# A change to a kernel

A Trainium2 kernel in Tile. Each change is traced through the code before it is run; then its result is given, and at the end why.

## The inputs

From the reference program:

~~~python
kernel_name = 'mk_recurrent_d1_jaxref_r4_19e06c'
def setup_inputs(seed: int=0):
    np.random.seed(seed)
    _w = jnp.asarray
    def _L0_attn_setup():
        import jax, jax.numpy as jnp
        import numpy as np
        EMBED_DIM = 256
        NUM_HEADS = 16
        CONTEXT = 250
        MAX_PERIOD = 10000.0
        HEAD_DIM = EMBED_DIM // NUM_HEADS
        def _apply_rope(q, k):
            B, H, T, D = q.shape
            ds = jnp.arange(D // 2, dtype=jnp.float32)
            freqs = jnp.exp(ds * (-np.log(MAX_PERIOD) * 2.0 / D))
            ts = jnp.arange(T, dtype=jnp.float32)
            ang = ts[:, None] * freqs[None, :]
            cos = jnp.cos(ang)
            sin = jnp.sin(ang)
            def rot(x):
                xr = x.reshape(B, H, T, D // 2, 2)
                xa, xb = (xr[..., 0], xr[..., 1])
                ya = xa * cos - xb * sin
                yb = xa * sin + xb * cos
                return jnp.stack([ya, yb], axis=-1).reshape(B, H, T, D)
            return (rot(q), rot(k))
        key = jax.random.key(seed)
        k1, k2, k3 = jax.random.split(key, 3)
        B, T = (2, 512)
        query = jax.random.normal(k1, (B, T, EMBED_DIM), jnp.float32)
        in_proj_w = jax.random.normal(k2, (3 * EMBED_DIM, EMBED_DIM), jnp.float32) * EMBED_DIM ** (-0.5)
        out_proj_w = jax.random.normal(k3, (EMBED_DIM, EMBED_DIM), jnp.float32) * EMBED_DIM ** (-0.5)
        return {'query': query, 'in_proj_w': in_proj_w, 'out_proj_w': out_proj_w}
    _L0_attn_in = _L0_attn_setup()
    def _L0_ffn_setup():
        import jax, jax.numpy as jnp
        import numpy as np
        import math
        D_IN = 256
        FEATURES = (1024, 1024, 256)
        BATCH, SEQ = (8, 512)
        def _conn_dense(kernel_bool, x):
            w = jnp.where(kernel_bool, jnp.float32(1.0), jnp.float32(-1.0))
            return x @ w
        key = jax.random.key(seed)
        kx, kk0, kk1, kk2 = jax.random.split(key, 4)
        x = jax.random.normal(kx, (BATCH, SEQ, D_IN), dtype=jnp.float32)
        k0 = jax.random.randint(kk0, (2 * D_IN, FEATURES[0]), 0, 2).astype(jnp.bool_)
        k1 = jax.random.randint(kk1, (FEATURES[0], FEATURES[1]), 0, 2).astype(jnp.bool_)
        k2 = jax.random.randint(kk2, (FEATURES[1], FEATURES[2]), 0, 2).astype(jnp.bool_)
        s0 = jnp.asarray(1.0 / math.sqrt(2 * D_IN), dtype=jnp.float32)
        s1 = jnp.asarray(1.0 / math.sqrt(FEATURES[0]), dtype=jnp.float32)
        s2 = jnp.asarray(1.0 / math.sqrt(FEATURES[1]), dtype=jnp.float32)
        return {'x': x, 'k0': k0, 'k1': k1, 'k2': k2, 's0': s0, 's1': s1, 's2': s2}
    _L0_ffn_in = _L0_ffn_setup()
    _d = {'L0_attn_query': _L0_attn_in['query'], 'L0_attn_in_proj_w': _L0_attn_in['in_proj_w'], 'L0_attn_out_proj_w': _L0_attn_in['out_proj_w'], 'L0_ffn_k0': _L0_ffn_in['k0'], 'L0_ffn_k1': _L0_ffn_in['k1'], 'L0_ffn_k2': _L0_ffn_in['k2'], 'L0_ffn_s0': _L0_ffn_in['s0'], 'L0_ffn_s1': _L0_ffn_in['s1'], 'L0_ffn_s2': _L0_ffn_in['s2']}
    _x0 = _d['L0_attn_query']
    _d['L0_attn_query'] = jax.random.normal(jax.random.fold_in(jax.random.key(seed), 1), (8, 512, 256), dtype=_x0.dtype)
    del _x0
    return _d
~~~

## The kernel

This version passes the check below.

~~~python
import heapq
import itertools
from contextlib import ExitStack
import concourse.bass as bass
import concourse.tile as tile
from concourse import mybir
from concourse.bass import ds, ts
from concourse.masks import make_identity
from concourse._compat import with_exitstack
F32 = mybir.dt.float32
F32R = mybir.dt.float32r
F16 = mybir.dt.float16
U8 = mybir.dt.uint8
AF = mybir.ActivationFunctionType
ALU = mybir.AluOpType
HEADS = 16
CONTEXT = 250
MAX_PERIOD = 10000.0
EPS = 1e-5
MASKED = -1e30
LEAST, MOST = 1e-20, 1e30
LEAST_VAR = 1e-11
X_SCALE, W1_SCALE = 2.0 ** 7, 2.0 ** -10
@with_exitstack
def tile_attention_times_gated_ffn(
    ctx: ExitStack,
    tc: tile.TileContext,
    x: bass.AP,
    w_qkv: bass.AP,
    w_o: bass.AP,
    k0: bass.AP,
    k1: bass.AP,
    k2: bass.AP,
    s: bass.AP,
    rope: bass.AP,
    out: bass.AP,
):
    nc = tc.nc
    P = 128
    B, T, E = x.shape
    H = HEADS
    D = E // H
    NT = T // P
    EC = E // P
    F0, F1 = k0.shape[1], k1.shape[1]
    NF0, NF1 = F0 // P, F1 // P
    SEEN = (CONTEXT + P) // 2 * 2
    WIN = 3 * P
    NG = H // 4
    assert CONTEXT <= 2 * P and D == 16 and EC == 2 and NT == 4 and NG == 4
    const = ctx.enter_context(tc.tile_pool(name="const", bufs=1))
    xpool = ctx.enter_context(tc.tile_pool(name="xpool", bufs=1))
    one = ctx.enter_context(tc.tile_pool(name="one", bufs=1))
    stacks = ctx.enter_context(tc.tile_pool(name="stacks", bufs=2))
    turned = ctx.enter_context(tc.tile_pool(name="turned", bufs=1))
    work = ctx.enter_context(tc.tile_pool(name="work", bufs=2))
    small = ctx.enter_context(tc.tile_pool(name="small", bufs=4))
    hpool = ctx.enter_context(tc.tile_pool(name="hpool", bufs=1))
    probs = ctx.enter_context(tc.tile_pool(name="probs", bufs=2))
    dram = ctx.enter_context(tc.tile_pool(name="dram", bufs=2, space=bass.MemoryType.DRAM))
    PSUM = bass.MemoryType.PSUM
    ps_s = ctx.enter_context(tc.tile_pool(name="ps_s", bufs=2, space=PSUM))
    ps_o = ctx.enter_context(tc.tile_pool(name="ps_o", bufs=1, space=PSUM))
    ps_m = ctx.enter_context(tc.tile_pool(name="ps_m", bufs=3, space=PSUM))
    xs = {}
    def load_x(b, t):
        xs[b, t] = xpool.tile([P, E], F32, tag=f"x{t}", name=f"x_{b}_{t}")
        queue = nc.scalar if b == 0 and t >= NT // 2 else nc.sync
        queue.dma_start(xs[b, t], x[b, ts(t, P), :])
    raw = ctx.enter_context(ExitStack())
    raw_pool = raw.enter_context(tc.tile_pool(name="raw", bufs=1))
    s_sb = const.tile([P, 5], F32, name="s_sb")
    first_half, second_half = s_sb[:, 3:4], s_sb[:, 4:5]
    wqkv_sb = const.tile([P, EC, 3 * E], F32, name="wqkv_sb")
    wo_sb = const.tile([P, EC, E], F32, name="wo_sb")
    rope_sb = const.tile([P, 2, T], F32, name="rope_sb")
    kb0 = raw_pool.tile([P, 2 * EC, F0], U8, name="kb0")
    kb1 = raw_pool.tile([P, NF0, F1], U8, name="kb1")
    kb2 = raw_pool.tile([P, NF1, E], U8, name="kb2")
    for t in range(NT):
        load_x(0, t)
    nc.scalar.dma_start(s_sb, s)
    nc.scalar.dma_start(wqkv_sb, w_qkv.rearrange("(c p) f -> p c f", p=P))
    nc.sync.dma_start(kb0, k0.rearrange("(c p) f -> p c f", p=P))
    nc.sync.dma_start(rope_sb, rope.rearrange("i p t -> p i t"))
    nc.scalar.dma_start(kb1, k1.rearrange("(c p) f -> p c f", p=P))
    nc.sync.dma_start(kb2, k2.rearrange("(c p) f -> p c f", p=P))
    nc.sync.dma_start(wo_sb, w_o.rearrange("(c p) f -> p c f", p=P))
    ident = const.tile([P, P], F32, name="ident")
    make_identity(nc, ident)
    ones = const.tile([P, NT], F32, name="ones")
    nc.gpsimd.memset(ones, 1.0)
    minus_half = const.tile([P, NT], F32, name="minus_half")
    nc.gpsimd.memset(minus_half, -0.5)
    v_pad = const.tile([P, NT, H // 2, 3, D], F32, name="v_pad")
    nc.gpsimd.memset(v_pad, 1.0)
    counts = const.tile([P, 3 * B], F32, name="counts")
    w0, w1, w2 = (
        {
            p: const.tile(shape, dt, name=f"w{i}{p}_sb")
            for p, dt in (("h", F16), ("l", F32R))
        }
        for i, shape in enumerate(([P, EC, F0], [P, NF0, F1], [P, NF1, E]))
    )
    sgn = const.tile([P, 3], F32, name="sgn")
    sgnx = const.tile([P, 1], F32, name="sgnx")
    sgn2 = const.tile([P, 3], F32, name="sgn2")
    sgnn = const.tile([P, 3], F32, name="sgnn")
    scales = const.tile([P, 2], F32, name="scales")
    def signs():
        nc.vector.tensor_scalar(sgn2, s_sb[:, 0:3], 0.0, None, ALU.is_gt)
        nc.vector.tensor_scalar(sgnn, s_sb[:, 0:3], 0.0, None, ALU.is_lt)
        nc.vector.tensor_tensor(sgn, sgn2, sgnn, ALU.subtract)
        nc.vector.tensor_scalar(sgnx, sgn[:, 0:1], X_SCALE, None, ALU.mult)
        nc.vector.tensor_scalar(sgn2, sgn, 2.0 * W1_SCALE, None, ALU.mult)
        nc.vector.tensor_scalar(sgnn, sgn, -W1_SCALE, None, ALU.mult)
    def make_w0(c):
        nc.vector.tensor_tensor(w0["h"][:, c], kb0[:, c], kb0[:, EC + c], ALU.subtract)
        nc.scalar.copy(w0["l"][:, c], w0["h"][:, c])
    def make_w1(f, p, engine):
        w, k = w1[p][:, :, ts(f, P)], kb1[:, :, ts(f, P)]
        if engine is nc.scalar:
            nc.scalar.activation(w, k, AF.Identity, bias=sgnn[:, 1:2], scale=sgn2[:, 1:2])
        else:
            engine.tensor_scalar(w, k, sgn2[:, 1:2], sgnn[:, 1:2], ALU.mult, ALU.add)
    def make_w2():
        for p in "hl":
            nc.gpsimd.tensor_scalar(w2[p], kb2, 2.0, -1.0, ALU.mult, ALU.add)
        mag = small.tile([P, 3], F32, tag="mag", name="mag")
        nc.vector.tensor_tensor(mag, s_sb[:, 0:3], sgn, ALU.mult)
        nc.vector.tensor_scalar(
            mag[:, 0:1], mag[:, 0:1], 8.0 / (X_SCALE * W1_SCALE), mag[:, 1:2],
            ALU.mult, ALU.mult,
        )
        nc.vector.tensor_tensor(scales[:, 0:1], mag[:, 0:1], s_sb[:, 2:3], ALU.mult)
        nc.vector.tensor_scalar(scales[:, 1:2], scales[:, 0:1], -1.0, None, ALU.mult)
    SEQ = 42.0
    L1, L2, L3 = 0.87, 3.45, 1.87
    states = {}
    def warm():
        pw = ps_m.tile([P, P], F32, tag="mm", name="warm")
        for n in range(16):
            nc.tensor.matmul(pw, ident, ident, start=(n == 0), stop=(n == 15))
    def run(pieces):
        clock, count_, due = 0.0, itertools.count(), []
        def follow(at, more):
            for delay, f in more if isinstance(more, list) else ():
                heapq.heappush(due, (at + delay, next(count_), f))
        for _, cost, f in sorted(pieces, key=lambda piece: piece[0]):
            while due and due[0][0] <= clock:
                at, _, g = heapq.heappop(due)
                follow(at, g())
            more = f()
            clock += cost
            follow(clock, more)
        while due:
            at, _, g = heapq.heappop(due)
            follow(at, g())
    def stats(b):
        st = states[b] = {}
        mv = small.tile([P, NT, 2], F32, tag="mv", name=f"mv_{b}")
        rstd = small.tile([P, NT], F32, tag="rstd", name=f"rstd_{b}")
        for t in range(NT):
            bn = small.tile([P, 6], F32, tag="bn", name=f"bn_{b}_{t}")
            nc.vector.bn_stats(bn, xs[b, t])
            nc.vector.bn_aggr(mv[:, t, :], bn)
        nc.vector.tensor_scalar(rstd, mv[:, :, 1], EPS, None, ALU.add)
        nc.gpsimd.tensor_tensor(rstd, rstd, minus_half, ALU.pow)
        nc.vector.scalar_tensor_tensor(
            mv[:, :, 1], mv[:, :, 1], LEAST_VAR, ones, ALU.is_ge, ALU.mult,
            accum_out=counts[:, 2 * B + b : 2 * B + b + 1],
        )
        st["mv"], st["rstd"] = mv, rstd
    def norm(b, t):
        st = states[b]
        xn = st["xn", t] = work.tile([P, E], F32, tag="xn", name=f"xn_{b}_{t}")
        nc.vector.tensor_scalar(
            xn, xs[b, t], st["mv"][:, t, 0:1], st["rstd"][:, t : t + 1],
            ALU.subtract, ALU.mult,
        )
    def turn_x(b, t, plain=False):
        st = states[b]
        xn = st.pop(("xn", t))
        if t == 0:
            st["xT"] = one.tile([P, EC, T], F32, tag="xT", name=f"xT_{b}")
            if plain:
                st["xp"] = one.tile([P, EC, T], F32, tag="xl", name=f"xp_{b}")
            else:
                for p, dt in (("h", F16), ("l", F32R)):
                    st["x" + p] = one.tile([P, EC, T], dt, tag="x" + p, name=f"x{p}_{b}")
        pt = ps_m.tile([P, EC, P], F32, tag="mm", name=f"xnT_ps_{b}_{t}")
        for c in range(EC):
            nc.tensor.transpose(pt[:, c, :], xn[:, ts(c, P)], ident)
        if plain:
            nc.vector.tensor_copy(st["xT"][:, :, ts(t, P)], pt)
            nc.scalar.mul(st["xp"][:, :, ts(t, P)], pt, sgnx)
            return
        hi, lo = (st["x" + p][:, :, ts(t, P)] for p in "hl")
        def parts_():
            xT = st["xT"][:, :, ts(t, P)]
            if b == 0:
                nc.scalar.copy(xT, pt)
            else:
                nc.vector.tensor_copy(xT, pt)
            nc.scalar.mul(hi, pt, sgnx)
        def low():
            nc.vector.scalar_tensor_tensor(lo, pt, sgnx, hi, ALU.mult, ALU.subtract)
        return [(0.0, parts_), (0.5, low)]
    def project_v(b, t):
        st = states[b]
        v = ps_m.tile([P, H // 2, 2, D], F32, tag="mm", name=f"v_ps_{b}_{t}")
        for c in range(EC):
            nc.tensor.matmul(
                v.rearrange("p n s d -> p (n s d)"),
                st["xT"][:, c, ts(t, P)],
                wqkv_sb[:, c, 2 * E :],
                start=(c == 0),
                stop=(c == EC - 1),
            )
        return [(0.0, lambda: nc.scalar.copy(v_pad[:, t, :, 0:3:2, :], v))]
    def project(b, what, part):
        st = states[b]
        col = E * "qk".index(what) + P * "ab".index(part)
        ps = ps_m.tile([P, T], F32, tag="mm", name=f"{what}{part}_ps_{b}")
        for c in range(EC):
            nc.tensor.matmul(
                ps, wqkv_sb[:, c, ds(col, P)], st["xT"][:, c, :],
                start=(c == 0), stop=(c == EC - 1),
            )
        m = turned.tile(
            [P, 2, T], F32, tag=f"m{part}", name=f"m_{what}{part}_{b}",
            bufs=2 if part == "a" else 1,
        )
        st[what, part] = m
        def times(i):
            nc.vector.tensor_tensor(
                m[:, i], ps, rope_sb[:, i if part == "a" else 1 - i], ALU.mult
            )
        def both():
            times(0)
            times(1)
            if part == "b":
                return [
                    (1.4, lambda: rotate(b, what)),
                    (4.0 if b else 7.0, lambda: split_hi(b, what)),
                    (5.1 if b else 8.2, lambda: split_lo(b, what)),
                ]
        return [(0.0, both)]
    def rotate(b, what):
        st = states[b]
        m, n = st[what, "a"], st.pop((what, "b"))
        for i, op in enumerate((ALU.subtract, ALU.add)):
            nc.gpsimd.tensor_tensor(m[:, i], m[:, i], n[:, i], op)
    def to_dram(b, what, part, tile_):
        st = states[b]
        for turn in range(2 if what == "q" else 1):
            if part == 0:
                st["dram", what, turn] = dram.tile(
                    [P, 4, T], F32, tag=f"{what}{turn}", name=f"d{what}{turn}_{b}"
                )
            nc.sync.dma_start(
                st["dram", what, turn][:, ds(2 * (part ^ turn), 2), :], tile_.bitcast(F32)
            )
    def split_hi(b, what):
        st = states[b]
        hi = st["hi"] = turned.tile([P, 2, T], F32R, tag="hi", name=f"{what}h_{b}")
        nc.scalar.copy(hi, st[what, "a"])
        to_dram(b, what, 0, hi)
    def split_lo(b, what):
        st = states[b]
        m = st.pop((what, "a"))
        lo = m.bitcast(F32R)
        nc.vector.tensor_tensor(lo, m, st["hi"].bitcast(F32), ALU.subtract)
        to_dram(b, what, 1, lo)
    def stack(b, g):
        st = states[b]
        for what in ("k0", "q0", "q1"):
            t = stacks.tile([P, T], F32R, tag=what, name=f"{what}_{b}_{g}")
            rows = st["dram", what[0], int(what[1])][32 * g : 32 * g + 32]
            nc.sync.dma_start(t.bitcast(F32), rows.rearrange("p n t -> (p n) t"))
            st[what, g] = t
    def prepare(b, plain=False):
        if b == 0:
            at = dict(stats=-40, norm=-38, x=-36, k=0, q=3, v=9.2)
            dx, dp, dv = 1.0, 1.5, 1.5
        else:
            at = dict(stats=9 if b > 1 else 12, norm=12.9, x=15, k=22, q=25, v=SEQ + 0.6)
            dx, dp, dv = 1.7, 1.5, 1.0
            at = {n: SEQ * (b - 1) + f for n, f in at.items()}
        out = [(at["stats"], 0, lambda: stats(b))]
        for t in range(NT):
            out += [
                (at["norm"] + dx * t, 0, lambda t=t: norm(b, t)),
                (at["x"] + dx * t, 0.25, lambda t=t: turn_x(b, t, plain)),
                (at["v"] + dv * t, 0.87, lambda t=t: project_v(b, t)),
            ]
        for what in "kq":
            out += [
                (at[what], 1.75, lambda w=what: project(b, w, "a")),
                (at[what] + dp, 1.75, lambda w=what: project(b, w, "b")),
            ]
        return out
    def layer(b, name, src, w, f, part=0, parts_=1, cols=slice(0, T)):
        st = states[b]
        nc_in = w["l"].shape[1]
        if f == 0 and part == 0 and cols.start == 0:
            for p, dt in (("h", F16), ("l", F32R)):
                st[name + p] = hpool.tile(
                    [P, NF0, T], dt, tag=f"{name}{p}", name=f"{name}{p}_{b}"
                )
        if part == 0:
            st["h"] = ps_m.tile([P, T], F32, tag="mm", name=f"h_ps_{b}_{f}")
        ph = st["h"][:, cols]
        of_both = [(p, c) for p in "hl" for c in range(nc_in)]
        n = len(of_both)
        for k in range(n * part // parts_, n * (part + 1) // parts_):
            p, c = of_both[k]
            nc.tensor.matmul(
                ph, w[p][:, c, ts(f, P)], st[src + p][:, c, cols],
                start=(k == 0), stop=(k == n - 1),
            )
        if part + 1 < parts_:
            return
        hi, lo = (st[name + p][:, f, cols] for p in "hl")
        def low():
            nc.vector.scalar_tensor_tensor(lo, ph, 0.0, hi, ALU.max, ALU.subtract)
        high = lambda: nc.scalar.activation(hi, ph, AF.Relu)
        return [(0.0, high), (0.6 if f + 1 < NF0 else 0.0, low)]
    def last(b, t, how):
        st = states[b]
        pz = ps_m.tile([P, E], F32, tag="mm", name=f"z_ps_{b}_{t}")
        if how == "at once":
            for c in range(NF1):
                nc.tensor.matmul(
                    pz, st["h2p"][:, c, ts(t, P)], w2["l"][:, c].bitcast(F32),
                    start=(c == 0), stop=(c == NF1 - 1),
                )
        else:
            for p in "hl":
                for c in range(NF1):
                    nc.tensor.matmul(
                        pz, st["h2" + p][:, c, ts(t, P)], w2[p][:, c],
                        start=(c == 0 and p == "h"), stop=(c == NF1 - 1 and p == "l"),
                    )
        gate = st["gate", t] = outs.tile([P, E], F32, tag=f"gate{t}", name=f"gate_{b}_{t}")
        if how == "final":
            den = denominator(b, t)
            def ends():
                nc.scalar.activation(den, pz, AF.Exp, scale=scales[:, 1:2])
                nc.vector.scalar_tensor_tensor(
                    gate, pz, scales[:, 0:1], st["att", t], ALU.mult, ALU.mult
                )
                return [(0.5, add)]
            def add():
                nc.scalar.activation(den, den, AF.Identity, bias=1.0)
                return [(0.4, final)]
            def final():
                nc.vector.reciprocal(den, den)
                nc.vector.tensor_tensor(gate, gate, den, ALU.mult)
                nc.vector.tensor_tensor(gate, gate, st["xr", t], ALU.add)
                nc.sync.dma_start(out[b, ts(t, P), :], gate)
            return [(0.0, ends)]
        def scale():
            nc.vector.tensor_scalar(gate, pz, scales[:, 0:1], None, ALU.mult)
            if how != "later":
                return [(0.5, lambda: gate_ready(b, t))]
        return [(0.0, scale)]
    def plain_ffn(b):
        st = states[b]
        for name, src, w in (("h1p", "xp", w0["l"]), ("h2p", "h1p", w1["l"])):
            h = st[name] = hpool.tile(
                [P, NF0, T], F32, tag=name[:2] + "l", name=f"{name}_{b}"
            )
            n = w.shape[1]
            for f in range(NF0):
                ps = ps_m.tile([P, T], F32, tag="mm", name=f"f_h_{b}_{f}")
                for c in range(n):
                    nc.tensor.matmul(
                        ps, w[:, c, ts(f, P)].bitcast(F32), st[src][:, c, :],
                        start=(c == 0), stop=(c == n - 1),
                    )
                nc.scalar.activation(h[:, f], ps, AF.Relu)
    def denominator(b, t):
        return work.tile([P, E], F32, tag="den", name=f"den_{b}_{t}")
    def gate_ready(b, t):
        st = states[b]
        gate, den = st["gate", t], denominator(b, t)
        nc.scalar.activation(den, gate, AF.Exp, scale=-1.0)
        def add():
            nc.gpsimd.tensor_scalar(den, den, 1.0, None, ALU.add)
            return [(0.9, invert_)]
        def invert_():
            nc.vector.reciprocal(den, den)
            return [(1.8, lambda: nc.gpsimd.tensor_tensor(gate, gate, den, ALU.mult))]
        return [(0.5, add)]
    HALF = NF1 * L2 / 2 + 2 * L3
    def last_at(b, t):
        if b + 1 < B:
            return SEQ * (b + 1) + 2 * L1 * (t + 1) + L3 * t
        half = t // 2
        return SEQ * b + NF0 * L1 + NT * L3 + HALF * (half + 1) - 2 * L3 + L3 * (t % 2)
    def late(b, t):
        if b + 1 == B:
            return SEQ * b + 40.0 + 0.9 * t
        return SEQ * (b + 1) + (31.0 + 3.5 * t if b + 2 < B else 18.0 + 2.5 * t)
    def finish_ffn(b, t, how):
        out = [(last_at(b, t), L3, lambda: last(b, t, how))]
        if how == "later":
            out.append((late(b, t) - 4.0, 0, lambda: gate_ready(b, t)))
        return out
    def ffn(b):
        now = SEQ * b + (NT * L3 if b == 0 else 0)
        out = []
        for f in range(NF0):
            out.append((now, L1, lambda f=f: layer(b, "h1", "x", w0, f)))
            now += L1
            if f % 2 and b > 0:
                now += L3
        if b + 1 == B:
            for half in range(2):
                cols = ts(half, T // 2)
                for f in range(NF1):
                    out.append((
                        now, L2 / 2,
                        lambda f=f, cols=cols: layer(b, "h2", "h1", w1, f, cols=cols),
                    ))
                    now += L2 / 2
                now += 2 * L3
            return out
        for f in range(NF1):
            for i in range(2):
                out.append(
                    (now, L2 / 2, lambda f=f, i=i: layer(b, "h2", "h1", w1, f, i, 2))
                )
                now += L2 / 2
        return out
    seen = [min(SEEN, T - j * P) for j in range(NT)]
    assert seen == [378, 378, 256, 128]
    cut = T - seen[0]
    whole_0, whole_1, whole_2, whole_3 = ((j, 0, n) for j, n in enumerate(seen))
    left_1, right_1 = (1, 0, cut), (1, cut, seen[1] - cut)
    steps = [
        [(0, *whole_0), (0, *left_1)],
        [(0, *right_1), (0, *whole_2)],
        [(0, *whole_3), (1, *whole_0)],
        [(1, *whole_1), (1, *whole_3)],
        [(1, *whole_2), (2, *whole_2)],
        [(2, *whole_0), (2, *left_1)],
        [(2, *right_1), (2, *whole_3), (3, *whole_3)],
        [(3, *whole_0), (3, *left_1)],
        [(3, *right_1), (3, *whole_2)],
    ]
    used = [[n for n, step_ in enumerate(steps) if g in {x[0] for x in step_}] for g in range(NG)]
    pending = []
    def once(f):
        calls = [f]
        return lambda: calls.pop()() if calls else None
    def scores(b, i):
        st = states[b]
        sc = [
            ps_s.tile([P, 2, T], F32, tag="sc", name=f"sc_{b}_{i}_{half}")
            for half in range(2)
        ]
        off = 0
        for g, j, first, n in steps[i]:
            for turn in range(2):
                for r in range(4):
                    row = slice(32 * r, 32 * r + 32)
                    nc.tensor.matmul(
                        sc[r // 2][:, r % 2, ds(off, n)],
                        st["k0", g][row, ts(j, P)],
                        st[f"q{turn}", g][row, ds(j * P + first, n)],
                        start=(turn == 0),
                        stop=(turn == 1),
                        skip_group_check=True,
                    )
            off += n
        return sc, off
    def exponentials(b, i, sc, n):
        p = probs.tile([P, 4, T], F32, tag="p", name=f"p_{b}_{i}")
        def exps():
            for half in range(2):
                nc.scalar.activation(
                    p[:, 2 * half : 2 * half + 2, :n], sc[half][:, :, :n], AF.Exp,
                    scale=D ** -0.5,
                )
            return [(1.8, masks)]
        masks = once(lambda: mask(i, p))
        return p, masks, once(exps)
    def mask(i, p):
        off = 0
        for g, j, first, n in steps[i]:
            if first == 0:
                block = p[:, :, ds(off, P)]
                nc.gpsimd.affine_select(
                    out=block, in_=block, compare_op=ALU.is_ge, fill=0.0,
                    base=0, pattern=[[0, 4], [1, P]], channel_multiplier=-1,
                )
            beyond = first + n - CONTEXT
            if beyond > 0:
                block = p[:, :, ds(off + n - beyond, beyond)]
                nc.gpsimd.affine_select(
                    out=block, in_=block, compare_op=ALU.is_ge,
                    fill=0.0, base=-1, pattern=[[0, 4], [-1, beyond]],
                    channel_multiplier=1,
                )
            off += n
    def v_columns(j, g, r):
        of_pair = v_pad[:, j, 4 * (g // 2) + r].rearrange("p three d -> p (three d)")
        return of_pair[:, ds(D * (g % 2), 2 * D)]
    over = []
    def values(b, i, p):
        st = states[b]
        blocks, off = [], 0
        for g, j, first, n in steps[i]:
            blocks.append((g, j, first, n, p, off))
            off += n
        g = over[0][0] if over else blocks[0][0]
        assert over or i == 0 or st["group"] == g or blocks[0][1:3] == (0, 0)
        now = [x for x in over + blocks if x[0] == g]
        now.sort(key=lambda x: x[1:3] != (0, 0))
        over[:] = [x for x in blocks if x[0] != g]
        if now[0][1:3] == (0, 0):
            st["po"] = ps_o.tile([P, T], F32, tag="po", name=f"po_{b}_{g}")
            st["group"] = g
        po = st["po"]
        done = i >= used[g][-1]
        for k, (_, j, first, n, p_, off) in enumerate(now):
            for r in range(4):
                nc.tensor.matmul(
                    po[32 * r : 32 * r + 32, ds(j * P + first, n)],
                    v_columns(j, g, r),
                    p_[:, r, ds(off, n)],
                    start=(j == 0),
                    stop=(done and k == len(now) - 1),
                    skip_group_check=True,
                )
        if done:
            return [(0.0, lambda: keep(b, g, po))]
    def keep(b, g, po):
        st = states[b]
        if g % 2 == 0:
            for name, rows in (("V", first_half), ("S", second_half)):
                tile_ = st["half", name] = outs.tile(
                    [P, T], F32, tag=f"{name}{g // 2}", name=f"{name}_{b}_{g}",
                    bufs=2 if name == "V" else 1,
                )
                nc.scalar.mul(tile_, po, rows)
        else:
            for name, rows in (("V", second_half), ("S", first_half)):
                tile_ = st[name, g // 2] = st.pop(("half", name))
                nc.vector.scalar_tensor_tensor(tile_, po, rows, tile_, ALU.mult, ALU.add)
    def flush():
        if pending:
            *before, of_step = pending.pop()
            for f in before:
                f()
            return values(*of_step)
    def step(b, i):
        sc, n = scores(b, i)
        had = len(pending)
        more = flush() or []
        p, masks, exps = exponentials(b, i, sc, n)
        pending.append((exps, masks, (b, i, p)))
        return [(-0.7 if had else 0.0, exps)] + more
    def attention(b, among):
        first, end = SEQ * b + (18.6 if b == 0 else 0.0), ends_at(b)
        inside = sorted((at, cost) for at, cost, _ in among if first <= at < end)
        whole = sum(cost for _, cost in inside)
        times, done = [], 0.0
        for at, cost in inside:
            if len(times) < len(steps) and done * len(steps) >= whole * len(times):
                times.append(at - 0.01)
            done += cost
        out = []
        for n in range(len(steps)):
            out.append((times[n], 1.7, lambda n=n: step(b, n)))
        for g in range(NG):
            at = times[used[g - 2][-1]] + 0.01 if g > 1 else first - (10.0 if b else 2.0)
            if b and g == 1:
                at = first + 0.01
            out.append((at, 0, lambda g=g: stack(b, g)))
        if b + 1 == B:
            out.append((end, 0.7, flush))
        return out
    def ends_at(b):
        return SEQ * b + (30.0 if b + 1 == B else SEQ)
    def invert(b, pair, n):
        part = states[b]["S", pair][:, ts(n, T // 4)]
        nc.vector.reciprocal(part, part)
    def divide(b, pair):
        st = states[b]
        V, S = st["V", pair], st["S", pair]
        R = turned.tile([P, 2, T], F32, tag="hi", name=f"R_{b}_{pair}")[:, 0]
        nc.vector.stream_shuffle(R, S, [(n + D) % 32 for n in range(32)])
        def product():
            nc.gpsimd.tensor_tensor(V, V, R, ALU.mult)
            nc.gpsimd.tensor_scalar(R, S, 1 / MOST, None, ALU.is_ge)
            return [(8.0 if b + 1 < B else 1.5, count)]
        def count():
            n = 2 * b + pair
            nc.vector.scalar_tensor_tensor(
                R, S, 1 / LEAST, R, ALU.is_le, ALU.mult, accum_out=counts[:, n : n + 1]
            )
        return [(2.0, product)]
    def project_o(b, t, final=False):
        st = states[b]
        pp = ps_m.tile([P, E], F32, tag="mm", name=f"att_ps_{b}_{t}")
        for c in range(EC):
            nc.tensor.matmul(
                pp, st["V", c][:, ts(t, P)], wo_sb[:, c, :],
                start=(c == 0), stop=(c == EC - 1),
            )
        xr = work.tile([P, E], F32, tag="xr", name=f"xr_{b}_{t}")
        nc.sync.dma_start(xr, x[b, ts(t, P), :])
        st["xr", t] = xr
        if final:
            att = st["att", t] = work.tile([P, E], F32, tag="xn", name=f"att_{b}_{t}")
            return [(0.0, lambda: nc.scalar.copy(att, pp))]
        def product():
            y = st["gate", t]
            nc.vector.tensor_tensor(y, pp, y, ALU.mult)
            return [(0.5, store)]
        def store():
            y = st.pop(("gate", t))
            nc.gpsimd.tensor_tensor(y, y, xr, ALU.add)
            nc.sync.dma_start(out[b, ts(t, P), :], y)
        return [(0.0, product)]
    def finish(b, final=False):
        out = []
        for t in range(NT):
            end = final and t >= NT // 2
            out.append((late(b, t), 0.87, lambda t=t, end=end: project_o(b, t, end)))
        return out
    def divisions(b):
        out = []
        for pair in range(2):
            if b + 1 < B:
                first, d = (SEQ * b + 29.0, 2.0) if pair == 0 else (SEQ * (b + 1) + 4.2, 2.0)
            else:
                first, d = SEQ * b + (20.0 if pair == 0 else 30.6), 1.3
            for n in range(4):
                out.append((first + d * n, 0, lambda p=pair, n=n: invert(b, p, n)))
            out.append((first + d * 4, 0, lambda p=pair: divide(b, p)))
        return out
    whole = small.tile([1, 1], mybir.dt.int32, tag="whole", name="whole")
    def add_up():
        total = ps_m.tile([1, 3 * B], F32, tag="mm", name="total")
        nc.tensor.matmul(total, ones[:, 0:1], counts, start=True, stop=True)
        found_f = small.tile([1, 1], F32, tag="found", name="found_f")
        nc.vector.tensor_reduce(found_f, total, mybir.AxisListType.X, ALU.add)
        nc.vector.tensor_copy(whole, found_f)
    outs = None
    def swap():
        nonlocal outs
        raw.close()
        outs = ctx.enter_context(tc.tile_pool(name="outs", bufs=1))
    everything = [
        (-38.5, 0, signs), (-40.5, 0, warm),
        (18.2, 0, make_w2), (22.5, 0, swap), (SEQ * (B - 1) + 45.0, 0, add_up),
    ]
    for c in range(EC):
        everything.append((-30 + 0.1 * c, 0, lambda c=c: make_w0(c)))
    for w, f, at, engine in (
        ("l", 0, -20, nc.gpsimd), ("l", 1, -19, nc.gpsimd), ("l", 2, -18, nc.gpsimd),
        ("h", 0, -17, nc.scalar), ("h", 1, -16, nc.scalar), ("h", 2, 5, nc.gpsimd),
        ("l", 3, 9.0, nc.gpsimd), ("l", 4, 9.1, nc.gpsimd), ("l", 5, 9.2, nc.gpsimd),
        ("l", 6, 9.3, nc.gpsimd), ("l", 7, 9.4, nc.gpsimd), ("h", 3, 15.2, nc.scalar),
        ("h", 4, 17.0, nc.scalar), ("h", 5, 18.7, nc.scalar), ("h", 6, 20.4, nc.scalar),
        ("h", 7, 22.2, nc.scalar),
    ):
        everything.append((at, 0, lambda f=f, w=w, e=engine: make_w1(f, w, e)))
    for b in range(B):
        everything += prepare(b) + ffn(b)
        for t in range(NT):
            how = "later" if b + 1 < B else "soon" if t < NT // 2 else "final"
            everything += finish_ffn(b, t, how)
            if b + 1 < B:
                at = SEQ * b + 1.5 if b else 2.0
                everything.append((at + t, 0, lambda b=b, t=t: load_x(b + 1, t)))
        everything += divisions(b) + finish(b, b + 1 == B)
    for b in range(B):
        everything += attention(b, everything)
    ET = mybir.EngineType
    with tc.manual_schedule(engines={ET.PE, ET.DVE, ET.Activation, ET.Pool, ET.SP}):
        run(everything)
    n_rows = P * 2 * B * T + B * T
    found = nc.values_load(whole[0:1, 0:1], min_val=0, max_val=n_rows)
    def shifted(b, g, t, r, po):
        st = states[b]
        row = slice(32 * r, 32 * r + 32)
        j0 = max(0, t - 2)
        n = (t + 1 - j0) * P
        h = 4 * g + r
        sc = ps_s.tile([P, 2, T], F32, tag="sc", name=f"f_sc_{b}_{t}_{h}")
        for turn in range(2):
            nc.tensor.matmul(
                sc[:, 0, :n],
                st[f"q{turn}", g][row, ts(t, P)],
                st["k0", g][row, ds(j0 * P, n)],
                start=(turn == 0),
                stop=(turn == 1),
            )
        p = probs.tile([P, 4, WIN], F32, tag="p", name=f"f_p_{b}_{t}_{h}")
        x_, e, eT = p[:, 0, :n], p[:, 1, :n], p[:, 2, :]
        nc.scalar.copy(x_, sc[:, 0, :n])
        off = (t - j0) * P
        nc.gpsimd.affine_select(
            out=x_, in_=x_, compare_op=ALU.is_ge, fill=MASKED,
            base=off, pattern=[[-1, n]], channel_multiplier=1,
        )
        nc.gpsimd.affine_select(
            out=x_, in_=x_, compare_op=ALU.is_ge, fill=MASKED,
            base=CONTEXT - 1 - off, pattern=[[1, n]], channel_multiplier=-1,
        )
        top = small.tile([P, 1], F32, tag="top", name=f"f_top_{b}_{t}_{h}")
        nc.vector.tensor_reduce(top, x_, mybir.AxisListType.X, ALU.max)
        nc.vector.tensor_scalar(x_, x_, top, None, ALU.subtract)
        nc.scalar.activation(e, x_, AF.Exp, scale=D ** -0.5)
        pt = ps_s.tile([P, 2, T], F32, tag="sc", name=f"f_pt_{b}_{t}_{h}")
        for j in range(n // P):
            nc.tensor.transpose(pt[:, 0, ts(j, P)], e[:, ts(j, P)], ident)
        nc.scalar.copy(eT[:, :n], pt[:, 0, :n])
        for j in range(n // P):
            nc.tensor.matmul(
                po[32 * r : 32 * r + 32, ts(t, P)],
                v_columns(j0 + j, g, r),
                eT[:, ts(j, P)],
                start=(j == 0),
                stop=(j == n // P - 1),
            )
    with tc.If(found < n_rows):
        for b in range(B):
            for t in range(NT):
                load_x(b, t)
            run(prepare(b, plain=True))
            plain_ffn(b)
            for t in range(NT):
                run(finish_ffn(b, t, "at once"))
            for g in range(NG):
                stack(b, g)
                po = ps_o.tile([P, T], F32, tag="po", name=f"f_po_{b}_{g}")
                for t in range(NT):
                    for r in range(4):
                        shifted(b, g, t, r, po)
                keep(b, g, po)
            run(divisions(b))
            run(finish(b))
def _rope(t, d):
    import numpy as np
    i = np.arange(d // 2, dtype=np.float32)
    freqs = np.exp(i * np.float32(-np.log(MAX_PERIOD) * 2.0 / d)).astype(np.float32)
    ang = np.arange(t, dtype=np.float32)[:, None] * freqs[None, :]
    both = np.stack([np.cos(ang).T, np.sin(ang).T])
    return np.tile(both, (1, HEADS, 1)).astype(np.float32)
def kernel(**inputs):
    import numpy as np
    import concourse.bacc as bacc
    from concourse.bass_utils import run_bass_kernel_spmd
    given = {k: np.asarray(v) for k, v in inputs.items()}
    x = given["L0_attn_query"]
    B, T, E = x.shape
    D = E // HEADS
    pairs = np.arange(E).reshape(HEADS, D // 2, 2).transpose(2, 0, 1).reshape(-1)
    by_place = np.arange(E).reshape(2, 2, 4, D).transpose(0, 2, 1, 3).reshape(-1)
    order = np.concatenate([pairs, E + pairs, 2 * E + by_place])
    scales = [given[f"L0_ffn_s{i}"].reshape(()) for i in range(3)]
    s = np.tile(np.array(scales + [0, 0], np.float32), (128, 1))
    s[:, 3] = np.arange(128) % 32 < D
    s[:, 4] = 1 - s[:, 3]
    laid_out = {
        "x": x,
        "w_qkv": given["L0_attn_in_proj_w"][order].T,
        "w_o": given["L0_attn_out_proj_w"].T[by_place],
        "k0": given["L0_ffn_k0"],
        "k1": given["L0_ffn_k1"],
        "k2": given["L0_ffn_k2"],
        "s": s,
        "rope": _rope(T, D),
    }
    nc = bacc.Bacc(
        "TRN2", target_bir_lowering=False, num_devices=1, dynamic_dma_scratch_size=1024
    )
    arrays, args = {}, []
    for name, a in laid_out.items():
        a = np.ascontiguousarray(a)
        arrays[f"in_{name}_dram"] = a
        args.append(
            nc.dram_tensor(
                f"in_{name}_dram", a.shape, mybir.dt.from_np(a.dtype), kind="ExternalInput"
            ).ap()
        )
    args.append(nc.dram_tensor("out_dram", (B, T, E), F32, kind="ExternalOutput").ap())
    with tile.TileContext(nc) as tc:
        tile_attention_times_gated_ffn(tc, *args)
    r = run_bass_kernel_spmd(nc, [arrays], core_ids=[0])
    return r.results[0]["out_dram"]
~~~

## The check

Each version is built for the chip and then run in the instruction-level simulator with its race detector on. The run must end, and the outputs must be finite and agree with the reference within bounds. A version can fail by a data race, a semaphore race, a deadlock, NaN or inf, wrong values, a read of memory that it has not written, or a refusal by the build. The simulator fills memory that was never written with NaN and refuses most reads of bytes that still belong to an earlier tile. Tile gives a tile its slot at its first write; tiles of one tag take their slots in the order in which the code first writes them, while other ready work may be reordered; a deadlock over slots is found when the kernel is built.

## Change 1, to the kernel above

~~~diff
--- before.py
+++ after.py
@@ -284,8 +284,8 @@
             at = dict(stats=-40, norm=-38, x=-36, k=0, q=3, v=9.2)
             dx, dp, dv = 1.0, 1.5, 1.5
         else:
-            at = dict(stats=9 if b > 1 else 12, norm=12.9, x=15, k=22, q=25, v=SEQ + 0.6)
-            dx, dp, dv = 1.7, 1.5, 1.0
+            at = dict(stats=9 if b > 1 else 12, norm=14.9, x=17, k=22, q=25, v=SEQ + 0.6)
+            dx, dp, dv = 1.3, 1.5, 1.0
             at = {n: SEQ * (b - 1) + f for n, f in at.items()}
         out = [(at["stats"], 0, lambda: stats(b))]
         for t in range(NT):
@@ -479,14 +479,16 @@
     def exponentials(b, i, sc, n):
         p = probs.tile([P, 4, T], F32, tag="p", name=f"p_{b}_{i}")
         def exps():
-            for half in range(2):
-                nc.scalar.activation(
-                    p[:, 2 * half : 2 * half + 2, :n], sc[half][:, :, :n], AF.Exp,
-                    scale=D ** -0.5,
-                )
-            return [(1.8, masks)]
+            half_of(0)
+            return [(0.3, second)]
+        def half_of(half):
+            nc.scalar.activation(
+                p[:, 2 * half : 2 * half + 2, :n], sc[half][:, :, :n], AF.Exp,
+                scale=D ** -0.5,
+            )
+        second = once(lambda: half_of(1) or [(1.2, masks)])
         masks = once(lambda: mask(i, p))
-        return p, masks, once(exps)
+        return p, lambda: (second(), masks()), once(exps)
     def mask(i, p):
         off = 0
         for g, j, first, n in steps[i]:
@@ -564,7 +566,7 @@
         pending.append((exps, masks, (b, i, p)))
         return [(-0.7 if had else 0.0, exps)] + more
     def attention(b, among):
-        first, end = SEQ * b + (18.6 if b == 0 else 0.0), ends_at(b)
+        first, end = SEQ * b + (20.6 if b == 0 else 0.0), ends_at(b)
         inside = sorted((at, cost) for at, cost, _ in among if first <= at < end)
         whole = sum(cost for _, cost in inside)
         times, done = [], 0.0
@@ -595,8 +597,10 @@
         nc.vector.stream_shuffle(R, S, [(n + D) % 32 for n in range(32)])
         def product():
             nc.gpsimd.tensor_tensor(V, V, R, ALU.mult)
+            return [(3.0 if b + 1 < B else 0.0, below)]
+        def below():
             nc.gpsimd.tensor_scalar(R, S, 1 / MOST, None, ALU.is_ge)
-            return [(8.0 if b + 1 < B else 1.5, count)]
+            return [(4.0 if b + 1 < B else 1.5, count)]
         def count():
             n = 2 * b + pair
             nc.vector.scalar_tensor_tensor(
~~~

### Trace

1. The hunks in order.
   - `prepare`, b>0: norm moves to 14.9, x to 17, dx to 1.3. It touches tags `xn` (2 slots), `xT`/`xh`/`xl` (1 slot each), `mm` (3 PSUM slots), and indirectly the step times.
   - `exponentials`: the two ACT exponentials become two callbacks, `exps` then `second`, with `masks` after. It touches tags `sc` (2 slots of 2 banks) and `p` (2 slots).
   - `attention`, b=0: `first` goes from 18.6 to 20.6. It moves `times` and the stack loads.
   - `divide`: the second Pool write of R becomes `below`; `count` follows it. It touches tag `hi` (1 slot), S and `counts`.

2. Order of norms and turns. Norms fall at 14.9, 16.2, 17.5, 18.8 and turns at 17, 18.3, 19.6, 20.9. Could norm 2 block DVE on an `xn` slot whose reader comes later? Turn 0 (17) precedes norm 2 (17.5), and turn 1 (18.3) precedes norm 3 (18.8), so each slot's readers are already queued. `stats` at 9 or 12 still comes first. `project` k is at 22, after turn 3; `parts_` has delay 0.0 and is popped before the next piece, so xT is whole.

3. Reuse of `xT`, `xh`, `xl`. Readers of the previous batch are project_v (0.6 to 3.6 relative for b>0, 9.2 to 13.7 for b=0) and layer h1, which starts its last f before 14.44. The new first write is at 17, later than the old 15. No reader is queued after its overwrite.

4. `mm` slots around `low`. Could PE wait for a turn's `low` while DVE, ahead of `low`, waits for that PE work? `low` is due 0.5 after the turn; the next costed piece advances at least 0.87 in nearly all places (another turn adds 0.25). At turn 2 the layer piece at 19.615 costs 1.725, and `low` (due at 0.5) pops before that layer's callbacks (due at 1.725). No fourth `mm` consumer gets ahead of it.

5. The split exponentials. Case A, run drives it: `exps` emits half 0 and returns `[(0.3, second)]`; `second` emits half 1, and as `half_of` returns None, the `or` yields `[(1.2, masks)]`. Case B, `flush` drives it: `before` is `exps` and the lambda `(second(), masks())`. Case C, `exps` ran and `second` is only due: flush runs `second`, then `masks`; the later pop finds `calls` empty and returns None, which `follow` ignores through `isinstance(more, list)`. In all three the order is half 0, half 1, mask, values. The names `second`, `half_of` and `masks` are bound before any call.

6. Could `scores` of step i+1 need the `sc` slot before half 1 of step i is queued? With `had`, `exps` is due at clock-0.7 and `second` at clock-0.4, so both pop before the next piece. For the first step `second` is due at clock+0.3: turn 3 adds 0.25, then the layer at 21.34 adds 1.725, and it pops before step 1. Even late, `flush` queues ACT's half 1 right after the next `scores`, before any further PE piece, and half 1 needs only scores already on PE, so no cycle forms. Half 0 may read `sc[0]` while PE fills `sc[1]`; these are separate tiles of two banks each, and the Trainium skill's PSUM page names a collision only for the same bank and quadrant.

7. Step times for b=0, by hand. Pieces from 20.6: the turn at 20.9 (0.25), twelve h2 halves from 21.34 (1.725 each), k and q (7.0). The whole is 27.95, a ninth 3.106. The times are about 20.89, 22.19, 24.78, 26.49, 26.505, 28.99, 32.99, 36.855, 40.305: nine entries, so `times[n]` exists. The fifth is close: 12.425 against 12.422. Had it missed, the next piece would have taken it.

8. Does `keep` use `outs` while it is None? Group 0 ends at step 2, flushed by step 3 at 26.49; `swap` is at 22.5. All w1 reads of the raw tiles are at 22.2 or before.

9. Stack loads for b=0. Groups 0 and 1 load at 18.6, later than before, after the dram writes; group 2 at 24.79 (used at 26.505); group 3 at 26.515 (used at 32.99). `stack(1, 0)` at 32 precedes step 6 at 32.99, whose reads hold group 2's slot, so SP blocks there. Does step 6 need a later SP instruction? Its group 2 and 3 loads are already queued at 24.79 and 26.515, so no cycle. The old `first` also gives 32.99: 21.05 against a threshold of 19.78.

10. Is batch 1's q in dram before `stack(1, 0)`? `split_lo` is due 5.1 clock units after the piece at 26.5. Costs until 32 are 1.7 + 1.725 + 1.725 + 1.7 + 1.725 + 1.725 = 10.3, so it is emitted. The k halves, from 23.5, finish earlier still, and q's hi follows k's lo.

11. A middle batch, b=1. The whole is 57.0, a ninth 6.333. The fourth time moves from 14.99 to 14.89 and the fifth from 20.09 to 20.89; the sixth (24.78) and seventh (28.23) stay. Group 3's stack moves to 20.90, before step 6. The last batch has no next `prepare`, so its times are unchanged.

12. `divide`. `below` overwrites R after `product` read it, and `count` reads it after. Tile sees both the write-after-read and the read-after-write on R. Total delay to `count` falls from 2+8 to 2+3+4, so R's `hi` slot and S free earlier. Pair 1: divide at 12.2 relative, next `hi` write near 29. For the last batch the delays are 0.0 and 1.5, total unchanged, well before `add_up` at 45. V is still written in `product` at the same delay, so project_o sees it.

13. Pool neighbours between `product` and `below`, such as masks, the add of 1 to `den` and gate multiplies, all work in place on tiles written by instructions already queued, so Pool cannot be held by something behind `below`. `tensor_scalar` on SBUF is the same instruction as before; no PSUM operand reaches Pool.

14. The fallback. `run(divisions(b))` has zero costs, so divide 1 is emitted before `count` 0; `shuffle` 1 then needs R_0 released. This sits outside `manual_schedule`, where ready work may be reordered, and `below` adds no dependency of R_0 on R_1. `prepare(plain=True)` keeps its relative order.

15. Weighing. No lost ordering, missing name, slot cycle or changed arithmetic was found. The riskiest new access is half 1 of the exponentials, deferred into its own callback behind half 0 and needed ahead of the mask; `lambda: (second(), masks())` with `once` closes it. The remaining doubt is a slot cycle in the manual order. The forecast is a pass.

Verdict before the run: it passes the check (chance of passing: 90 in 100).

### Result

The version passed the check.

## Why change 1 passed

A near version read memory that it had not written, or went out of bounds:

~~~text
RuntimeError: Attempt to read data for sbuf tensor xT_1_402 (id: 69) accessed memory that's potentially conflicting with
  - xT_0_188 (line 185, id: 42)
~~~

From that version to this one:

~~~diff
--- before.py
+++ after.py
@@ -286,5 +286,5 @@
         else:
             at = dict(stats=9 if b > 1 else 12, norm=14.9, x=17, k=22, q=25, v=SEQ + 0.6)
-            dx, dp, dv = 1.7, 1.5, 1.0
+            dx, dp, dv = 1.3, 1.5, 1.0
             at = {n: SEQ * (b - 1) + f for n, f in at.items()}
         out = [(at["stats"], 0, lambda: stats(b))]
~~~

The place most easily broken is `project(b, "k", "a")`, placed at `k=22`, whose matmul reads all T columns of `st["xT"][:, c, :]`. Those columns are filled by four `turn_x` pieces at `at["x"] + dx * t`. `run` sorts pieces by their first number, and the copies stay in the written order under `manual_schedule`. So turn 3 must be placed below 22.

Here `x=17` with `dx = 1.3` gives 17, 18.3, 19.6 and 20.9. `parts_` has delay 0.0, so it is popped before the next piece and the fourth quarter of xT is written before k reads it.

The near version keeps `dx = 1.7`: 17, 18.7, 20.4, 22.1. Turn 3 follows k "a", so in batch 1 the last 128 columns are unwritten when read. With one `xT` slot those bytes still belong to batch 0's tile, which the message reports as `xT_1_402` conflicting with `xT_0_188`. The message does not name the reading instruction, but the code leaves only k "a": it is the one reader of batch 1's `xT` placed before turn 3, and the piece that the 0.1 crosses. In the kernel before the change, `x=15` with 1.7 ended at 20.1, which protected it.

The deciding rule comes from the code, the sort in `run`; the refusal comes from the stated check.

On a chip. No chip run of this version is shown, and a pass in the simulator leaves that open.

The trace in hindsight. The forecast was right. Step 2 decided it with "`project` k is at 22, after turn 3", although step 15 then named the deferred second exponential as the riskiest access and passed over this margin.

Step 11 is false in "the fourth time moves from 14.99 to 14.89". Before the change norm 1 stood at 12.9 + 1.7 = 14.6, and zero-cost pieces also count in `inside`. After the half at 14.44 the sum is 17.92 + 1.725 = 19.645, above 19.0, so the old fourth time was 14.59. The same oversight makes "seventh (28.23)" false: before the half at 26.515 the sum is 37.995, short of 38.0, and the next piece is the zero-cost `gate_ready` at 27, so the seventh time is 26.99 in both versions.

Step 3 is false in "Readers of the previous batch are project_v" and layer h1: `project` also reads xT. Its last such read, at 25 + 1.5 relative to the batch before, is still earlier than the next overwrite.

Step 1 is false in "the second Pool write of R": the first Pool instruction of `product` writes V, so the one moved to `below` is the only Pool write of R. Step 12 is false in "next `hi` write near 29": `split_hi` is due 4.0 clock units after the k piece at 23.5, and the costs 1.7 + 1.725 + 1.75 pass that before the piece at 26.5. The count of pair 1 still comes earlier.

The result settles the doubt about "a slot cycle in the manual order": none was found.

To carry over. When start times or spacings of pieces in a manually ordered schedule change, compute the last producer's position (start plus spacing times the last index) and compare it with the first consumer that reads the whole tile.
